# A change to a kernel

A Trainium2 kernel in raw Bass. Each change is traced through the code before it is run; then its result is given, and at the end why.

## The inputs

The reference program's inputs, by name, type and shape:

~~~text
x: float32 [64, 64, 256]
cond_1024: float32 [64, 256]
L0_cond_Wx: float32 [256, 1024]
L0_cond_Wh: float32 [256, 1024]
L0_cond_b: float32 [1024]
L0_ffn_w_gate: float32 [768, 256]
L0_ffn_w_up: float32 [768, 256]
L0_ffn_w_down: float32 [256, 768]
L1_cond_Wx: float32 [256, 256]
L1_cond_Wh: float32 [256, 256]
L1_cond_b: float32 [256]
L1_ffn_router_w: float32 [256, 8]
L1_ffn_router_b: float32 [8]
L1_ffn_sw1: float32 [256, 512]
L1_ffn_sb1: float32 [512]
L1_ffn_sw2: float32 [512, 256]
L1_ffn_sb2: float32 [256]
L1_ffn_rw1: float32 [8, 256, 512]
L1_ffn_rb1: float32 [8, 512]
L1_ffn_rw2: float32 [8, 512, 256]
L1_ffn_rb2: float32 [8, 256]
~~~

## The kernel

This version passes the check below. Parts that the changes do not touch are left out, as marked.

~~~python
from contextlib import ExitStack
import concourse.bass as bass
from concourse import mybir
ALU = mybir.AluOpType
ACT = mybir.ActivationFunctionType
AX = mybir.AxisListType
F32 = mybir.dt.float32
F16 = mybir.dt.float16
I16 = mybir.dt.int16
U16 = mybir.dt.uint16
I32 = mybir.dt.int32
U32 = mybir.dt.uint32
ds = bass.ds
P = 128
N = 64
T = 64
D = 256
KD = D // P
SC = KD * N
TILES = T // 2
GATES = 4 * D
# ... lines 22 to 24 left out
HT = H1 // P
E = 8
SLOTS = E + 1
SUPERS = 8
SUPER_T = T // SUPERS
CH = 4
PAIRS = TILES // 2
NEXT = ((0, 1), (2, 3), (4,), (5,))
RNN_FROM = 5
UP_LEAD = 3
RNN_SLOTS = 3
EARLY = (PAIRS - RNN_FROM) * RNN_SLOTS
LAG = 3
# ... lines 38 to 44 stand in the diff
BLOCKS = CH * IT
WBLK = 32
PIECES = 3 * I0 // P
QMAX = 32767.0
TINY = 1e-12
WS = 256.0
BIAS_SLOTS0 = GATES // P
BIAS_SLOTS1 = D // P
GATE_ORDER = [2, 3, 0, 1, 6, 7, 4, 5]
XRING = 4
AHEAD = XRING - 1
STEPS = 2 * XRING
# ... lines 57 to 65 left out
HALVES = 2
UROWS = HALVES * P
UNITS = T * N * TOP_K // UROWS + E - 1
DUMMY = E - 1
ROW = 2 * D + 2 * (SLOTS + 1)
W_AT = D
DST_AT = D + SLOTS
RING = 4
TURNS = -(-UNITS // RING)
LAST = UNITS - RING * (TURNS - 1)
NOWHERE = 1.0e6
K_DST, K_LANE, K_BASE, K_UNIT = 0, TILES, TILES + HALVES, TILES + HALVES + E
K_TRASH = K_UNIT + UNITS
K_ORDER = K_TRASH + RING * HALVES
K_COLS = K_ORDER + E
def mixed_layers(nc, a, rows_dram, out):
    with ExitStack() as ctx:
        def sb(name, shape, dt):
            return ctx.enter_context(nc.sbuf_tensor(name, shape, dt))
        def sem(name):
            return ctx.enter_context(nc.semaphore(name))
        ps = ctx.enter_context(nc.psum_tensor("ps", [P, 8, 512], F32))
        big = sb("big", [P, BLOCKS * BLOCK], F32)
        big16 = big[:, :].bitcast(F16)
        xn = sb("xn", [P, TILES, D], F32)
# ... lines 91 to 95 left out
        wt_h = sb("wt_h", [P, PIECES, D], F16)
        wt_l = sb("wt_l", [P, PIECES, D], F16)
        rx_h = sb("rx_h", [P, KD * D], F16)
        rx_l = sb("rx_l", [P, KD * D], F16)
        rh_h = sb("rh_h", [P, KD * D], F16)
        rh_l = sb("rh_l", [P, KD * D], F16)
# ... lines 102 to 116 left out
        b1_n = sb("b1_n", [SLOTS * HT, P], F32)
        b1_t = sb("b1_t", [P, SLOTS * HT], F32)
        b2_raw = sb("b2_raw", [3 * SLOTS, D], F32)
        b2_x = sb("b2_x", [3 * SLOTS, D], F16)
# ... lines 121 to 126 left out
        before = sb("before", [P, E, E], F32)
# ... lines 128 to 135 left out
        cond_n = tmp[0:N, 0:D]
# ... lines 137 to 141 left out
        b2_hi = cstate[0:3 * SLOTS, 0:D // 2].bitcast(F16)
# ... lines 143 to 148 left out
        wn = part(4096, PIECES * D).rearrange("p (q c) -> p q c", c=D)
        wx_raw = part(8704, 2048)
        wh_raw = part(10752, 2048)
# ... lines 152 to 177 left out
        def h1(part_, ht):
            at = H1_AT + part_ * 2048 + ht * 512
# ... lines 180 to 193 left out
        tail32 = spare[:, 1424:1424 + RING * HALVES * (SLOTS + 1)].rearrange("p (u h c) -> p u h c", u=RING, h=HALVES)
        xtail = spare[:, 1424:1424 + RING * HALVES * (SLOTS + 1)].bitcast(F16).rearrange("p (u h c) -> p u h c", u=RING, h=HALVES)
        tiles_i = spare[:, 144:144 + E].bitcast(I32)
        fill_i = spare[:, 152:152 + HALVES * E].bitcast(U32)
        dst_i = spare[:, 176:176 + HALVES * RING].bitcast(U32)
# ... lines 199 to 201 left out
        UNIT_AT = H1_AT + 2 * HT * 512
        xrt = [big16[:, UNIT_AT + u * XT:UNIT_AT + (u + 1) * XT] for u in range(RING)]
        H = HT * UROWS
        H1R_AT = UNIT_AT + RING * XT
        h1r = [big16[:, H1R_AT + 2 * u * H:H1R_AT + 2 * (u + 1) * H] for u in range(2)]
        w9t = [big16[0:3 * SLOTS, H1R_AT + c * 512:H1R_AT + (c + 1) * 512] for c in range(SUPERS)]
        hfr = [tmp[:, 2048 + u * H:2048 + (u + 1) * H] for u in range(2)]
        yr = [tmp[:, u * HALVES * D:(u + 1) * HALVES * D] for u in range(RING)]
        reached = spare[:, 640:640 + UNITS * E].rearrange("p (i e) -> p i e", e=E)
        square = spare[:, 1504:1568].rearrange("p (e j) -> p e j", j=E)
        d_cond, d_wx, d_wh, d_b, d_rnn, d_moe_small, d_base = (
            sem(s) for s in ("d_cond", "d_wx", "d_wh", "d_b", "d_rnn", "d_moe_small", "d_base"))
        d_stage = [sem(f"d_stage{i}") for i in range(2)]
        d_x2 = [sem(f"d_x2_{i}") for i in range(4)]
        d_ffn = [sem(f"d_ffn{i}") for i in range(3)]
        d_x = [sem(f"d_x{i}") for i in range(len(X_CHUNKS) - 1)]
# ... lines 218 to 223 stand in the diff
        f_done, ig_done, o_done = sem("f_done"), sem("ig_done"), sem("o_done")
        f_tanh, ig_tanh, o_tanh, c_tanh = sem("f_tanh"), sem("ig_tanh"), sem("o_tanh"), sem("c_tanh")
        fc_done, ig_prod, c_done, hs_done, hmax_done = (
            sem(s) for s in ("fc_done", "ig_prod", "c_done", "hs_done", "hmax_done"))
        x_high, x_low, x_used = sem("x_high"), sem("x_low"), sem("x_used")
        bias_ps, bias_kept, fig_preset, o_preset = (
            sem(s) for s in ("bias_ps", "bias_kept", "fig_preset", "o_preset"))
        x_turned = [sem(f"x_turned{i}") for i in range(XRING)]
        wq_step = sem("wq_step")
        w_tr, wt_hi_done, wt_lo_done = sem("w_tr"), sem("wt_hi_done"), sem("wt_lo_done")
        m_col, m_row, m_top, m_all, m_step = (sem(s) for s in ("m_col", "m_row", "m_top", "m_all", "m_step"))
# ... lines 235 to 251 left out
        table, result_go = sem("table"), sem("result_go")
        u_load = [sem(f"u_load{i}") for i in range(RING)]
        u_turned = [sem(f"u_turned{i}") for i in range(RING)]
        u_out = [sem(f"u_out{i}") for i in range(RING)]
        u_up, u_gelu, u_hi, u_lo, u_down, u_y, u_dst = (
            sem(s) for s in ("u_up", "u_gelu", "u_hi", "u_lo", "u_down", "u_y", "u_dst"))
# ... lines 258 to 269 left out
        TABLE_STEPS = 11 + 16 + HALVES
# ... lines 271 to 286 left out
        def w0_parts():
            for hi, lo, raw, scale in ((wx_h, wx_l, wx_raw, WS), (wh_h, wh_l, wh_raw, WS / 2)):
                hv, lv, rv = (v.rearrange("p (k c) -> p k c", k=KD) for v in (hi, lo, raw))
                for c0, c1, f in ((0, 3 * D, 0.5), (3 * D, 4 * D, 1.0)):
                    yield hv[:, :, c0:c1], lv[:, :, c0:c1], rv[:, :, c0:c1], scale * f
        x_dram = a["x"]
        out_rows = out[0:T * N, :].rearrange("(n j tt) d -> tt n j d", tt=2, n=N)
        block = ctx.enter_context(nc.Block())
        @block.sync
        def _(sp):
            sp.dma_start(cond_n[:, :], a["cond_1024"]).then_inc(d_cond, 16)
            def load_x(i):
                j0, j1 = X_CHUNKS[i:i + 2]
                for tt in range(2):
# ... lines 301 to 307 stand in the diff
                sp.wait_ge(x_low, j + 1)
                if j >= XRING:
                    sp.wait_ge(x_used, j - XRING + 1)
# ... lines 311 to 319 stand in the diff
            load_x(3)
            sp.dma_start(wn[:, 0:IT, :], a["L0_ffn_w_gate"].rearrange("(q p) c -> p q c", p=P)).then_inc(d_ffn[0], 16)
            turn_x(4)
            for j in range(5, 12):
                turn_x(j)
            load_x(4)
            turn_x(12)
            sp.dma_start(wn[:, IT:2 * IT, :], a["L0_ffn_w_up"].rearrange("(q p) c -> p q c", p=P)).then_inc(d_ffn[1], 16)
            turn_x(13)
            sp.dma_start(wn[:, 2 * IT:3 * IT, :].rearrange("p (o s) c -> p o (s c)", o=KD),
                         a["L0_ffn_w_down"].rearrange("(o p) c -> p o c", p=P)).then_inc(d_ffn[2], 16)
            for j in range(14, TILES):
                turn_x(j)
            for dst, name in ((rx_raw, "L1_cond_Wx"), (rh_raw, "L1_cond_Wh")):
                sp.dma_start(dst.rearrange("p (k c) -> p k c", k=KD),
                             a[name].rearrange("(k p) c -> p k c", p=P)).then_inc(d_rnn, 16)
            sp.dma_start(wr_raw[:, :].rearrange("p (k c) -> p k c", k=KD),
                         a["L1_ffn_router_w"].rearrange("(k p) c -> p k c", p=P)).then_inc(d_rnn, 16)
            sp.dma_start(rb_all[:, :], a["L1_ffn_router_b"].rearrange("(a e) -> a e", a=1).broadcast_to([P, E])).then_inc(d_rnn, 16)
            sp.dma_start(consts[:, :], a["consts"]).then_inc(d_const, 16)
            sp.dma_start(b1_n[0:E * HT, :], a["L1_ffn_rb1"].rearrange("e (h c) -> (e h) c", c=P)).then_inc(d_moe_small, 16)
            sp.dma_start(b1_n[E * HT:SLOTS * HT, :], a["L1_ffn_sb1"].rearrange("(h c) -> h c", c=P)).then_inc(d_moe_small, 16)
            for g in range(0, 3 * SLOTS, SLOTS):
                sp.dma_start(b2_raw[g:g + E, :], a["L1_ffn_rb2"]).then_inc(d_moe_small, 16)
                sp.dma_start(b2_raw[g + E:g + SLOTS, :], a["L1_ffn_sb2"].rearrange("(a c) -> a c", a=1)
# ... lines 345 to 347 left out
            def store_base(s):
                sp.wait_ge(added, 2 * s + 3)
                for tt in range(2):
                    sp.dma_start(out_rows[tt, :, 4 * s:4 * s + 4, :],
                                 xn[tt * N:(tt + 1) * N, 4 * s:4 * s + 4, :]).then_inc(d_base, 16)
            def load_part(i):
# ... lines 354 to 358 left out
                if i >= 2:
                    sp.wait_ge(e_lo, i - 1)
                sp.dma_start(stage[i % 2].rearrange("p (k c) -> p k c", k=HT if m else KD), src).then_inc(d_stage[i % 2], 16)
            for n in range(PAIRS):
                if n == RNN_FROM:
                    for early_ in (2, 3):
                        sp.wait_ge(d_x2[early_], 32)
                if n >= RNN_FROM - 1 and n - RNN_FROM + 1 < EARLY_PARTS:
                    load_part(n - RNN_FROM + 1)
                sp.wait_ge(x2_lo, n + 1)
                for dst, src in ((xh_t, x2h[x2_slot(n)]), (xl_t, x2l[x2_slot(n)])):
                    sp.dma_start_transpose(dst[:, 2 * n:2 * n + 2, :, :].rearrange("p j k c -> p (j k) c"),
# ... lines 371 to 373 left out
            for s in range(4):
                store_base(s)
            sp.wait_ge(table, TABLE_STEPS)
            sp.wait_ge(d_dummy, 16)
            for s in range(SUPERS):
                sp.wait_ge(d_rows[s], 128)
            def load(i, u):
                tile = sp.value_load(unit_i[0:1, 1, ds(i, 1)], min_val=0, max_val=E * REGION // UROWS + DUMMY - 1)
                sp.dma_start_transpose(xrt[u].bitcast(I16).rearrange("p (q r) -> p q r", r=UROWS),
                                       rows_dram.rearrange("(a r) c -> a r c", r=UROWS)[
                                           ds(tile, 1), :, 0:2 * D].rearrange("a r c -> (a r) c")).then_inc(u_turned[u], 16)
                sp.dma_start(xtail[:, u, :, :].bitcast(I16),
# ... lines 386 to 392 stand in the diff
            for i in range(E):
                if i < RING:
                    load(i, i)
                else:
                    refill(i // RING, i % RING)
                if i == RING - 1:
                    for s in range(4, SUPERS):
                        store_base(s)
            with sp.Fori(E // RING, TURNS - 1) as g:
                for u in range(RING):
                    refill(g, u)
            for u in range(LAST):
                refill(TURNS - 1, u)
            for u in range(RING):
                sp.wait_ge(u_out[u], OUT0 + 16 * HALVES * (TURNS if u < LAST else TURNS - 1))
        @block.gpsimd
        def _(pool):
            n = 0
            def step(ins):
                nonlocal n
                n += 1
                ins.then_inc(const_step, 1)
# ... lines 415 to 434 left out
            pool.dma_start(rows_dram.rearrange("(a p) c -> p a c", p=P)[:, E * REGION // P:, :],
                           empty.bitcast(I16).unsqueeze(1).broadcast_to([P, DUMMY * HALVES, ROW])).then_inc(d_dummy, 16)
            def to_rows(src, index, done):
                pool.indirect_dma_start(rows_dram[:, :], bass.IndirectOffsetOnAxis(index, 0), src, None,
                                        bounds_check=E * REGION - 1, oob_is_err=False).then_inc(done, 16)
            def superchunk_rows(s, between=None):
                b, first = s // 2, 4 * (s % 2)
# ... lines 442 to 444 left out
                for tt in range(first, first + 4):
                    for j in range(TOP_K):
                        to_rows(rows[:, tt, :].bitcast(I16), row_j[:, b % 2, tt, j:j + 1], d_rows[s])
                    if tt == first + 2 and between is not None:
                        pool.wait_ge(filled, HALVES)
                        fill(between)
            def fill(e):
                for h in range(HALVES):
                    to_rows(empty.bitcast(I16), fill_i[:, h * E + e:h * E + e + 1], d_fill[e])
            for s in range(SUPERS - 1):
                superchunk_rows(s)
            superchunk_rows(SUPERS - 1, 0)
            for e in range(1, E):
                fill(e)
# ... lines 459 to 472 stand in the diff
                                                oob_is_err=True, compute_op=ALU.add).then_inc(u_out[u], 16)
            for u in range(RING):
                pool.dma_start(out[T * N + u * UROWS:T * N + (u + 1) * UROWS, :].rearrange("(h p) d -> p h d", p=P),
                               empty32[:, 0:D].unsqueeze(1).broadcast_to([P, HALVES, D])).then_inc(u_out[u], OUT0)
            pool.wait_ge(table, TABLE_STEPS)
            pool.wait_ge(d_base, 16 * 2 * SUPERS)
            with pool.Fori(0, TURNS - 1) as g:
                results(g, RING)
            results(TURNS - 1, LAST)
        @block.tensor
        def _(pe):
            pe.wait_ge(const_step, 3)
            pe.wait_ge(d_cond, 16)
            for k in range(KD):
                mm = pe.transpose(ps[:, 6, k * N:(k + 1) * N], cond_n[:, k * P:(k + 1) * P], ident[0:N, 0:N])
            mm.then_inc(cond_t, 1)
# ... lines 489 to 491 left out
            def biases(par):
                for bank, s0, s1 in ((0, 0, 2), (2, 2, 6), (4, 6, 8)):
                    mm = pe.matmul(ps[:, bank + par, 0:(s1 - s0) * P], brow0, sel0[:, s0 * P:s1 * P], start=True, stop=False,
                                   skip_group_check=True)
                mm.then_inc(bias_ps, 1)
            def x_part(slot, par, half):
                for s in range(4 * half, 4 * half + 4):
                    g = GATE_ORDER[s]
                    for k in range(KD):
                        cols = slice(k * GATES + g * P, k * GATES + (g + 1) * P)
                        for w, h in ((wx_h, 0), (wx_l, 0), (wx_h, 1)):
                            mm = pe.matmul(gate_ps(par, s), w[:, cols], xt[:, slot, h, k, :], start=False, stop=False,
                                           skip_group_check=True)
                if half:
                    mm.then_inc(x_used, 1)
            def h_part(t, u, par):
                def products(pairs, low):
                    for s, k in pairs:
                        g = GATE_ORDER[s]
                        cols = slice(k * GATES + g * P, k * GATES + (g + 1) * P)
                        for w in ((wh_h,) if low else (wh_h, wh_l)):
                            mm = pe.matmul(gate_ps(par, s)[:, u * N:(u + 1) * N], w[:, cols], hb[:, u, low, k * N:(k + 1) * N],
                                           start=False, stop=low == 1, skip_group_check=True)
                    return mm
# ... lines 516 to 525 left out
            def lstm_turn(i, pieces, last):
                for r in range(STEPS):
# ... lines 528 to 535 left out
                    for n, w in enumerate(pieces):
# ... lines 537 to 539 left out
                        for c in range(4):
                            mm = pe.transpose(ps[:, 6, c * P:(c + 1) * P], wd[:, c * P:(c + 1) * P], ident[:, :])
                        mm.then_inc(w_tr, 1)
# ... lines 543 to 550 left out
            x_part(0, 0, 1)
            pe.wait_ge(prep_v, PREP0)
            lstm_turn(0, (), False)
            with pe.Fori(1, 1 + LATE) as i:
                lstm_turn(i, (i - 1,), False)
            lstm_turn(6, (LATE, LATE + 1), False)
            lstm_turn(7, (LATE + 2, LATE + 3), True)
            def spread(n):
                pe.wait_ge(m_col, n + 1)
                pe.transpose(ps[0:1, 7, 0:P], colmax[:, n:n + 1], ident[:, :]).then_inc(m_row, 1)
                pe.wait_ge(m_top, n + 1)
                pe.matmul(ps[:, 7, 256 + n:257 + n], ones_row[:, :], top[:, n:n + 1],
# ... lines 563 to 569 stand in the diff
                        if first and it < 3 and before_ is not None:
                            pe.wait_ge(before_, BLOCKS + 1 + it)
# ... lines 572 to 577 stand in the diff
                                for w, x in ((wt_h, 0), (wt_l, 0), (wt_h, 1)):
                                    mm = pe.matmul(o, w[:, piece, k * P:(k + 1) * P], r[x][:, k, :, :],
                                                   start=n == 0, stop=n == 5)
                                    n += 1
                        mm.then_inc(pair_done, 1)
                        if first and it == spread_after:
                            for m in maxima:
                                spread(m)
                chunk(0, True)
                with pe.Fori(1, CH) as cc:
                    chunk(cc, False)
            spread(0)
            pe.wait_ge(wt_lo_done, PIECES // 2)
            ffn_pass(0, (pair_free_a, 0), chunk_ready=xq_lo)
# ... lines 592 to 594 left out
            def down_products(cc, j, it):
                pieces = slice(2 * IT + it // 2, 2 * IT + it // 2 + I0 // D + 1, I0 // D)
                cols = slice((it % 2) * P, (it % 2 + 1) * P)
                for h in range(2):
                    for w, x in ((wt_h, 0), (wt_l, 0), (wt_h, 1)):
                        at = (IT * cc + it) * 2 * BLOCK + x * BLOCK + (2 * j + h) * P
                        mm = pe.matmul(ps[:, j, h * D:(h + 1) * D], big16[:, ds(at, P)], w[:, pieces, cols],
                                       start=it == 0 and h == 0 and w is wt_h and x == 0,
                                       stop=it == IT - 1 and x == 1, skip_group_check=True)
                return mm
            def rnn_x(t):
# ... lines 606 to 609 left out
                pe.matmul(ps[:, 4 + t % 2, 0:SC], brow1[:, :], sel1[:, :], start=True, stop=False, skip_group_check=True)
                for o in range(KD):
                    for k in range(KD):
                        cols = slice(k * D + o * P, k * D + (o + 1) * P)
                        for w, v in ((rx_h, xh_t), (rx_l, xh_t), (rx_h, xl_t)):
                            pe.matmul(ps[:, 4 + t % 2, o * N:(o + 1) * N], w[:, cols],
                                      v[:, t // 2, k, t % 2 * N:(t % 2 + 1) * N], start=False, stop=False,
                                      skip_group_check=True)
            def rnn_h(t):
# ... lines 619 to 624 left out
                for low in (0, 1):
                    if low and t:
                        pe.wait_ge(r_lo, t)
                    for o in range(KD):
                        for k in range(KD):
                            cols = slice(k * D + o * P, k * D + (o + 1) * P)
                            for w in ((rh_h,) if low else (rh_h, rh_l)):
                                mm = pe.matmul(ps[:, 4 + t % 2, o * N:(o + 1) * N], w[:, cols], state(low, k),
                                               start=False, stop=low == 1, skip_group_check=True)
                mm.then_inc(r_sum, 1)
# ... lines 635 to 641 left out
            pe.transpose(ps[:, 6, 0:SLOTS * HT], b1_n[:, :], ident[0:SLOTS * HT, 0:SLOTS * HT]).then_inc(b1_tr, 1)
            for it in range(IT):
                pe.wait_ge(o_lo, it + 1)
                for j in range(4):
                    mm = down_products(0, j, it)
                    if it == IT - 1:
                        mm.then_inc(down, 1)
            for n in range(4, PAIRS):
# ... lines 650 to 652 left out
                for it in range(IT):
                    if n % 4 == 0:
                        pe.wait_ge(o_lo, IT * (n // 4) + it + 1)
                    mm = down_products(n // 4, n % 4, it)
                    if it == IT - 1:
                        mm.then_inc(down, 1)
                    if n >= RNN_FROM and it % 2:
                        rnn_step((n - RNN_FROM) * RNN_SLOTS + it // 2)
            def hidden_up(m):
                c, ht = m // 4, m % 4
                use = up_use(m)
                if ht == 0:
# ... lines 665 to 668 left out
                for k in range(KD):
                    for low, v in ((0, xh_t), (1, xh_t), (0, xl_t)):
                        at = E * EXP + low * 1024 + k * H1 + ht * P
                        mm = pe.matmul(ps[:, use % 3, :], big16[:, at:at + P], v[:, 4 * c:4 * c + 4, k, :],
                                       start=n == 0, stop=n == 5)
                        n += 1
                mm.then_inc(up1, 1)
            def hidden_down(m):
                c, ht = m // 4, m % 4
                pe.wait_ge(split_lo, 2 + m + 1)
                if ht == 0:
                    pe.wait_ge(added, 2 * c + 1)
                for tt in range(4):
                    for hp, wp in ((0, 0), (0, 1), (1, 0)):
                        at = E * EXP + 2048 + wp * 1024 + ht * D
                        pe.matmul(ps[:, 3 + tt // 2 * 3, (tt % 2) * D:(tt % 2 + 1) * D],
                                  h1(hp, ht)[:, tt * P:(tt + 1) * P], big16[:, at:at + D],
                                  start=ht == 0 and hp == 0 and wp == 0 and tt % 2 == 0, stop=False,
                                  skip_group_check=True)
                if ht == 3:
                    pe.wait_ge(bank_free, weight_use(c // 2) + 1)
                    for b in range(2):
                        for tt in (2 * b, 2 * b + 1):
                            mm = pe.matmul(ps[:, 3 + b * 3, (tt % 2) * D:(tt % 2 + 1) * D], w9t[c][:, tt * P:(tt + 1) * P],
                                           b2_x[:, :], start=False, stop=True, skip_group_check=True)
                        mm.then_inc(down1, 1)
            def router(b):
# ... lines 696 to 698 left out
                for tt in range(BT):
                    n = 0
                    for k in range(KD):
                        for parts, v in ((2, xh_t), (1, xl_t)):
                            mm = pe.matmul(ps[:, 7, 2 * tt * E:(2 * tt + parts) * E], v[:, BT * b + tt, k, :],
                                           wr[:, k, 0:parts, :], start=n == 0 and tt == 0, stop=n == 3,
                                           skip_group_check=True)
                            n += 1
                mm.then_inc(route, 1)
            def places(b):
                pe.wait_ge(route_c, b + 1)
                pe.matmul(ps[:, 7, PLACE_AT:PLACE_AT + BT * E], tri16[:, :], chosen[:, :, :], start=True, stop=False,
                          skip_group_check=True)
                for back in range(1, BT + 1):
                    mm = pe.matmul(ps[:, 7, PLACE_AT + back * E:PLACE_AT + (BT + 1) * E], ones16[:, :],
                                   chosen[:, 0:BT + 1 - back, :], start=False, stop=back == BT, skip_group_check=True)
                mm.then_inc(placed_sum, 1)
            def row_turn(s, b):
# ... lines 717 to 719 left out
                for t2 in range(2):
                    for part_, v in enumerate((xh_t, xl_t)):
                        for k in range(KD):
                            at = t2 * 512 + part_ * D + k * P
                            mm = pe.transpose(ps[:, use % 3, :].bitcast(F16)[:, at:at + P], v[:, 4 * s + 2 * b + t2, k, :],
                                              ident16[:, :])
                mm.then_inc(row_ps, 1)
            def weight_turn(b):
# ... lines 728 to 731 left out
                for tt in range(BT):
                    mm = pe.transpose(ps[0:3 * SLOTS, use % 3, :].bitcast(F16)[:, tt * P:(tt + 1) * P], w9x[:, tt, :],
                                      ident16[:, :])
                mm.then_inc(w9_tr, 1)
            pe.wait_ge(x2_new, PAIRS - 3)
            pe.wait_ge(b1_ready, 1)
            pe.wait_ge(e_lo, PARTS.index((E, 1)) + 1)
            for m in range(STAGES + LAG):
                t = EARLY + 2 * m
                if m == 1:
                    pe.wait_ge(x2_new, PAIRS)
                if m < STAGES:
                    hidden_up(m)
                if t < T:
# ... lines 746 to 751 stand in the diff
                    row_turn(2 * b, 0)
                    row_turn(2 * b, 1)
                if m in SECOND_AT:
# ... lines 755 to 762 stand in the diff
                    weight_turn(SECOND_AT.index(m))
            pe.wait_ge(e_lo, 2 * SLOTS)
            pe.wait_ge(table, TABLE_STEPS)
            pe.wait_ge(bank_free, STAGES + 5 * SUPERS // 2)
            pe.wait_ge(added, 2 * SUPERS + 1)
            def expert(i):
                return pe.value_load(unit_i[0:1, 0, ds(i, 1)], min_val=0, max_val=E)
            def unit_up(i, g, u, e):
                pe.wait_ge(u_turned[u], 16 * g + 16)
                for ht in range(HT):
                    if ht % 2 == 0 and not (isinstance(i, int) and i < 2):
                        pe.wait_ge(u_gelu, 2 * i - 3 + ht // 2)
                    n = 0
                    for k in range(KD):
                        for low, x in ((0, 0), (1, 0), (0, 1)):
                            at = (x * KD + k) * UROWS
                            mm = pe.matmul(ps[:, 2 * (u % 2) + ht // 2, (ht % 2) * UROWS:(ht % 2 + 1) * UROWS],
                                           big16[:, ds(e * EXP + low * 1024 + k * H1 + ht * P, P)],
                                           xrt[u][:, at:at + UROWS], start=n == 0 and ht % 2 == 0, stop=n == 5,
                                           skip_group_check=True)
                            n += 1
                    if ht % 2:
                        mm.then_inc(u_up, 1)
            def unit_down(i, u, e):
                pe.wait_ge(u_lo, 2 * i + 2)
# ... lines 788 to 802 stand in the diff
                count = LAST if last else RING
                for u in range(count):
                    i = RING * g + u
                    if not (last and u + 1 >= count):
                        then = expert(i + 1)
                        unit_up(i + 1, g + (u + 1) // RING, (u + 1) % RING, then)
                    unit_down(i, u, now)
                    now = then
            units(0, False)
            with pe.Fori(1, TURNS - 1) as g:
                units(g, False)
            units(TURNS - 1, True)
        @block.scalar
        def _(act):
            b0 = a["L0_cond_b"].rearrange("(g c) -> g c", c=P)
            b1 = a["L1_cond_b"].rearrange("(g c) -> g c", c=P)
            for half in range(2):
                at = half * BIAS_SLOTS0
# ... lines 821 to 824 left out
                at = half * BIAS_SLOTS1
                act.dma_start(braw1[at:at + BIAS_SLOTS1, :], b1).then_inc(d_b, 16)
            act.sem_inc(pair_free_a, 3)
# ... lines 828 to 841 left out
            def x_up(j, slot, turn):
                if not (isinstance(turn, int) and turn == 0):
                    act.wait_ge(x_turned[slot], 16 * turn)
                act.activation(xs[:, slot, 0, :], xn[:, ds(j, 1), :].rearrange("p a c -> p (a c)"), ACT.Copy).then_inc(x_high, 1)
            def preset(par, bank, s0, s1, done):
                act.activation(ps[:, bank + par, 0:(s1 - s0) * P], bias_rows[:, s0 * P:s1 * P], ACT.Copy).then_inc(done, 1)
            def lstm_turn(i, pieces, last=False):
                for r in range(STEPS):
# ... lines 850 to 858 left out
                    for n, w in enumerate(pieces):
# ... lines 860 to 862 left out
                        act.activation(wt_h[:, ds(2 * w, 2), :], ps[:, 6, :].rearrange("p (q c) -> p q c", q=2), ACT.Copy,
# ... lines 864 to 867 left out
            act.wait_ge(d_wx, 16)
            for i, (hi, lo, raw, scale) in enumerate(w0_parts()):
                if i == 2:
                    act.wait_ge(d_wh, 16)
# ... lines 872 to 876 left out
            act.sem_inc(fig_preset, 1)
# ... lines 878 to 897 left out
            def blk(p):
                return big[:, ds(p * BLOCK, BLOCK)]
# ... lines 900 to 936 left out
            def o_integers(p, it, first):
                if not first:
# ... lines 939 to 961 left out
            act.activation(b1_t[:, :], ps[:, 6, 0:SLOTS * HT], ACT.Copy).then_inc(b1_ready, 1)
# ... lines 963 to 978 left out
            def gelu_pass(m, low):
                c, ht = m // 4, m % 4
# ... lines 981 to 983 left out
                ins = act.activation((hf[m % 2], h1(0, ht))[low], ps[:, up_use(m) % 3, :], ACT.Gelu, scale=1 / WS,
                                     bias=b1_t[:, HT * E + ht:HT * E + ht + 1])
                if low:
                    ins.then_inc(bank_free, 1)
            def rows_out(s, b):
# ... lines 989 to 991 left out
                first = 4 * (s % 2) + 2 * b
                act.activation(rows[:, first:first + 2, 0:2 * D],
# ... lines 994 to 998 left out
            def weights_out(b):
                act.wait_ge(w9_tr, b + 1)
                for c in (2 * b, 2 * b + 1):
                    ins = act.activation(w9t[c], ps[0:3 * SLOTS, weight_use(b) % 3, :].bitcast(F16)[:, c % 2 * 512:c % 2 * 512 + 512],
                                         ACT.Copy)
                ins.then_inc(bank_free, 1)
            for m in range(STAGES + LAG):
# ... lines 1006 to 1029 left out
            def unit_gelu(i, u):
                e = act.value_load(unit_i[0:1, 0, ds(i, 1)], min_val=0, max_val=E)
                for b in range(2):
# ... lines 1033 to 1035 left out
                    for ht in (2 * b, 2 * b + 1):
                        ins = act.activation(hfr[u % 2][:, ht * UROWS:(ht + 1) * UROWS],
                                             ps[:, 2 * (u % 2) + b, (ht % 2) * UROWS:(ht % 2 + 1) * UROWS], ACT.Gelu,
                                             scale=1 / WS, bias=b1_t[:, ds(HT * e + ht, 1)])
                    ins.then_inc(u_gelu, 1)
            unit_gelu(0, 0)
            def units(g, last):
                count = LAST if last else RING
                for u in range(count):
                    i = RING * g + u
                    if not (last and u + 1 >= count):
                        unit_gelu(i + 1, (u + 1) % RING)
# ... lines 1048 to 1052 left out
        def _(dve):
            dve.sem_inc(pair_free_v, 3)
            dve.sem_inc(prod, 2)
            dve.sem_inc(split_lo, 2)
            dve.sem_inc(added, 1)
            n_prep = 0
            def prep(ins):
                nonlocal n_prep
                n_prep += 1
                ins.then_inc(prep_v, 1)
# ... lines 1063 to 1086 left out
            def x_down(j, slot):
                dve.wait_ge(x_high, j + 1)
                dve.tensor_tensor(xs[:, slot, 1, :], xn[:, ds(j, 1), :].rearrange("p a c -> p (a c)"), xs[:, slot, 0, :],
# ... lines 1090 to 1103 left out
            for i, (hi, lo, raw, scale) in enumerate(w0_parts()):
# ... lines 1105 to 1109 left out
            def lstm_step(t, u, pair):
# ... lines 1111 to 1122 left out
                hi, h = hb[:, 1 - u, 0, :], hs[:, ds(t * SC, SC)]
# ... lines 1124 to 1130 left out
                if u:
                    dve.tensor_reduce(maxes[:, 0, ds(pair, 1)], hs[:, ds((t - 1) * SC, 2 * SC)], AX.X, ALU.max,
                                      apply_absolute_value=True).then_inc(hmax_done, 1)
            def lstm_turn(i, pieces, last=False):
                s16, i16 = blk_s[:, 0, :], blk_s[:, 1, :]
                for r in range(STEPS + 1):
# ... lines 1137 to 1141 left out
                    for n, w in enumerate(pieces):
                        raw = wn[:, ds(2 * w, 2), :].rearrange("p q (b c) -> p (q b) c", c=WBLK)
# ... lines 1144 to 1160 left out
                        if r == at[5]:
                            dve.wait_ge(wt_hi_done, w + 1)
                            dve.scalar_tensor_tensor(out=wt_l[:, ds(2 * w, 2), :],
                                                     in0=ps[:, 6, :].rearrange("p (q c) -> p q c", q=2), scalar=WS,
                                                     in1=wt_h[:, ds(2 * w, 2), :], op0=ALU.mult,
# ... lines 1166 to 1188 left out
            def mstep(ins):
                nonlocal n_step
                n_step += 1
                ins.then_inc(m_step, 1)
# ... lines 1193 to 1223 left out
            def blk(p):
                return big[:, ds(p * BLOCK, BLOCK)]
            def abs_max(out_, in_):
                return dve.tensor_reduce(out_, in_, AX.X, ALU.max, apply_absolute_value=True)
            with dve.Fori(0, CH) as cc:
                for it in range(IT):
                    dve.wait_ge(pair_free_a, 3 + IT * cc + it + 1)
                    abs_max(maxes[:, 1, ds(IT * cc + it, 1)], blk(IT * cc + it)).then_inc(gate_max, 1)
# ... lines 1232 to 1272 left out
            with dve.Fori(0, CH) as cc:
                for it in range(IT):
# ... lines 1275 to 1280 left out
                    abs_max(maxes[:, 1, ds(p, 1)], blk(p)).then_inc(prod_max, 1)
# ... lines 1282 to 1289 left out
            def o_split(p, it):
                dve.wait_ge(o_int, p + 1)
                hi = big16[:, ds(p * 2 * BLOCK, BLOCK)]
                lo = big16[:, ds(p * 2 * BLOCK + BLOCK, BLOCK)]
# ... lines 1294 to 1342 left out
            def link(ins):
                nonlocal n_route
                n_route += 1
                ins.then_inc(route_step, 1)
# ... lines 1347 to 1414 left out
            def row(ins):
                nonlocal n_table
                n_table += 1
                ins.then_inc(table, 1)
                dve.wait_ge(table, n_table)
            cnt, till, lim, over, first, end = (count[:, i, :] for i in range(6))
            unit = consts[:, K_UNIT:K_UNIT + UNITS]
            def table_fills():
# ... lines 1423 to 1425 left out
                row(dve.tensor_copy(first, tiles_i[:, :]))
                row(dve.tensor_scalar(till, first, 1.0, None, ALU.max))
                row(dve.scalar_tensor_tensor(out=lim, in0=till, scalar=float(UROWS), in1=cnt, op0=ALU.mult, op1=ALU.subtract))
                for h in range(HALVES):
# ... lines 1430 to 1434 left out
            def table_ends():
                row(dve.scalar_tensor_tensor(out=key, in0=consts[:, K_ORDER:K_ORDER + E], scalar=-1 / 16, in1=till,
                                             op0=ALU.mult, op1=ALU.add))
                row(dve.tensor_tensor(square, key.unsqueeze(1).broadcast_to([P, E, E]),
                                      key.unsqueeze(2).broadcast_to([P, E, E]), ALU.is_lt))
                row(dve.tensor_tensor(square, square, till.unsqueeze(1).broadcast_to([P, E, E]), ALU.mult))
                row(dve.tensor_reduce(first, square, AX.X, ALU.add))
                row(dve.tensor_tensor(end, first, till, ALU.add))
            def table_experts():
                row(dve.tensor_reduce(lead, till, AX.X, ALU.add))
                row(dve.tensor_scalar(lead, lead, -1.0, float(UNITS), ALU.mult, ALU.add))
                row(dve.tensor_scalar(turned, unit, lead, float(UNITS), ALU.is_lt, ALU.mult))
                row(dve.scalar_tensor_tensor(out=turned, in0=turned, scalar=lead, in1=unit, op0=ALU.subtract, op1=ALU.add))
                row(dve.tensor_tensor(reached, turned.unsqueeze(2).broadcast_to([P, UNITS, E]),
# ... lines 1449 to 1462 stand in the diff
                                             op0=ALU.add, op1=ALU.mult))
                row(dve.scalar_tensor_tensor(out=unit_f[:, 0, :], in0=unit_f[:, 0, :], scalar=REGION / UROWS, in1=turned,
                                             op0=ALU.mult, op1=ALU.add))
                row(dve.tensor_tensor(unit_i[:, 1, :], unit_f[:, 0, :], unit_f[:, 1, :], ALU.subtract))
                assert n_table == TABLE_STEPS, n_table
            for m in range(STAGES + LAG):
                t = EARLY + 2 * m
                if t < T:
                    rnn_low(t)
                if m in BATCH_AT:
                    logits(BATCH_AT.index(m))
# ... lines 1474 to 1478 left out
                    rnn_low(t + 1)
                if m in BATCH_AT:
                    top_two(BATCH_AT.index(m))
                if m - 1 in BATCH_AT:
                    places(BATCH_AT.index(m - 1))
                if m in SECOND_AT:
                    tails(2 * SECOND_AT.index(m) + 1)
                if m == TABLE_AT[0]:
                    table_fills()
                if m == TABLE_AT[1]:
                    table_ends()
# ... lines 1490 to 1495 stand in the diff
                if m in FILL_AT:
                    part_low(EARLY_PARTS + FILL_AT.index(m))
            def unit_split(i, u):
                for b in range(2):
                    n = 2 * i + b
                    cols = slice(b * 2 * UROWS, (b + 1) * 2 * UROWS)
                    dve.wait_ge(u_gelu, n + 1)
                    if b == 0 and not (isinstance(i, int) and i < 2):
                        dve.wait_ge(u_down, i - 1)
                    hi, lo = h1r[u % 2][:, 0:H][:, cols], h1r[u % 2][:, H:2 * H][:, cols]
                    dve.tensor_copy(hi, hfr[u % 2][:, cols]).then_inc(u_hi, 1)
                    dve.wait_ge(u_hi, n + 1)
# ... lines 1508 to 1524 stand in the diff
                for u in range(count):
                    i = RING * g + u
                    if not (last and u + 1 >= count):
                        unit_split(i + 1, (u + 1) % RING)
                    unit_result(i, g, u)
            units(0, False)
            with dve.Fori(1, TURNS - 1) as g:
                units(g, False)
            units(TURNS - 1, True)
_INS = ['x', 'cond_1024', 'L0_cond_Wx', 'L0_cond_Wh', 'L0_cond_b', 'L0_ffn_w_gate', 'L0_ffn_w_up', 'L0_ffn_w_down',
        'L1_cond_Wx', 'L1_cond_Wh', 'L1_cond_b', 'L1_ffn_router_w', 'L1_ffn_router_b', 'L1_ffn_sw1', 'L1_ffn_sb1',
        'L1_ffn_sw2', 'L1_ffn_sb2', 'L1_ffn_rw1', 'L1_ffn_rb1', 'L1_ffn_rw2', 'L1_ffn_rb2']
def kernel(**inputs):
# ... lines 1538 to 1550 left out
    k[:, K_LANE:K_LANE + HALVES] = lanes[:, None] + P * _np.arange(HALVES)
# ... lines 1552 to 1554 left out
    k[:, K_TRASH:K_ORDER] = T * N + lanes[:, None] + P * _np.arange(RING * HALVES)
# ... lines 1556 to 1558 left out
    out = nc.dram_tensor("out_0", (T * N + RING * UROWS, D), F32, kind="ExternalOutput").ap()
    mixed_layers(nc, args, rows, out)
    r = _run(nc, [arrays], core_ids=[0])
    return r.results[0]["out_0"][0:T * N].reshape(N, T, D)
~~~

## The check

Each version is built for the chip and then run in the instruction-level simulator with its race detector on. The run must end, and the outputs must be finite and agree with the reference within bounds. A version can fail by a data race, a semaphore race, a deadlock, NaN or inf, wrong values, a read of memory that it has not written, or a refusal by the build. The simulator fills memory that was never written with NaN and refuses most reads of bytes that still belong to an earlier tile. The race detector takes semaphore waits and drains, with what follows from them, as order. Queue order serves between TensorE's matmuls and transposes, except in the row-tile case below; on another engine it does not order a compute instruction's write after an earlier compute instruction's read, whatever the distance. It also counts as data races, when nothing orders them, two engines on one PSUM bank and 32-partition quadrant, reads included; two matmuls from different row tiles of one tiling mode into one bank and quadrant; and two Pool instructions in which different Q7 cores both read or both write the same 16 partitions, the cores being counted from each operand's start partition. A wait on an engine's compute instruction covers its earlier compute instructions. Most reads of SBUF or PSUM bytes last written under another tensor's name are refused, padding included.

## Change 1, to the kernel above

~~~diff
--- before.py
+++ after.py
@@ -38,7 +38,7 @@
 STAGES = 4 * SUPERS
 BATCH_AT = (0, 4, 9, 16)
 SECOND_AT = (2, 7, 11, 18)
-TABLE_AT = (18, 19, 20, 21)
+TABLE_AT = (18, 19, 21, 22, 23)
 BT = 8
 PLACE_AT = 128
 BLOCK = 1024
@@ -218,6 +218,7 @@
         const_step = sem("const_step")
         cond_t = sem("cond_t")
         prep_v = sem("prep_v")
+        u_half, u_down_a = sem("u_half"), sem("u_down_a")
         h_hi = sem("h_hi")
         h_lo = sem("h_lo")
         w0_hi = sem("w0_hi")
@@ -301,7 +302,7 @@
                     sp.dma_start(xn[tt * N:(tt + 1) * N, j0:j1, :],
                                  x_dram.rearrange("n (j tt) d -> tt n j d", tt=2)[tt, :, j0:j1, :]).then_inc(d_x[i], 16)
             load_x(0)
-            for dst, name, done in ((wx_raw, "L0_cond_Wx", d_wx), (wh_raw, "L0_cond_Wh", d_wh)):
+            def load_gates(dst, name, done):
                 sp.dma_start(dst.rearrange("p (k c) -> p k c", k=KD),
                              a[name].rearrange("(k p) c -> p k c", p=P)).then_inc(done, 16)
             def turn_x(j):
@@ -311,9 +312,11 @@
                 sp.dma_start_transpose(xt[:, j % XRING, :, :, :].rearrange("p h k c -> p (h k) c"),
                                        xs[:, j % XRING, :, :].rearrange("p h d -> p (h d)")
                                        ).then_inc(x_turned[j % XRING], 16)
-            load_x(1)
+            load_gates(wx_raw, "L0_cond_Wx", d_wx)
             turn_x(0)
             turn_x(1)
+            load_gates(wh_raw, "L0_cond_Wh", d_wh)
+            load_x(1)
             load_x(2)
             turn_x(2)
             turn_x(3)
@@ -386,7 +389,7 @@
                              rows_dram.rearrange("(a h p) c -> p a h c", h=HALVES, p=P)[
                                  :, ds(tile, 1), :, 2 * D:ROW].rearrange("p a h c -> p (a h) c")).then_inc(u_load[u], 16)
             def refill(g, u):
-                sp.wait_ge(u_dst, RING * g + u - RING + 1)
+                sp.wait_ge(u_y, RING * g + u - RING + 1)
                 load(RING * g + u, u)
             for e in range(E):
                 sp.wait_ge(d_fill[e], 16 * HALVES)
@@ -459,14 +462,14 @@
             def results(g, count):
                 for u in range(count):
                     i = RING * g + u
-                    pool.wait_ge(u_y, i + 1)
-                    pool.wait_ge(u_dst, i + 1)
                     first = pool.value_load(unit_i[0:1, 2, ds(i, 1)], min_val=0, max_val=UNITS)
                     for s in range(RING):
                         pool.wait_ge(u_out[s], (first + (RING - 1 - s)) // RING * (16 * HALVES) + OUT0)
-                    pool.sem_inc(result_go, 1)
+                    pool.wait_ge(u_dst, i + 1)
                     for h in range(HALVES):
                         at = HALVES * u + h
+                        pool.wait_ge(u_y if h else u_half, i + 1)
+                        pool.sem_inc(result_go, 1)
                         pool.indirect_dma_start(out[:, :], bass.IndirectOffsetOnAxis(dst_i[:, at:at + 1], 0),
                                                 yr[u][:, h * D:(h + 1) * D], None,
                                                 bounds_check=T * N + RING * UROWS - 1,
@@ -563,7 +566,7 @@
                           start=True, stop=True).then_inc(m_all, 1)
             def ffn_pass(first_piece, free, before_=None, maxima=(), chunk_ready=None, spread_after=2):
                 def chunk(cc, first):
-                    if chunk_ready is not None:
+                    if chunk_ready is not None and not first:
                         pe.wait_ge(chunk_ready, 2 * cc + 2)
                     for it in range(IT):
                         pe.wait_ge(free[0], free[1] + 1 + IT * cc + it)
@@ -572,6 +575,8 @@
                         piece = first_piece + it
                         for half in range(2):
                             o = ps[:, 2 * (it % 3) + half, :]
+                            if chunk_ready is not None and first and it == 0:
+                                pe.wait_ge(chunk_ready, half + 1)
                             r = [v[:, :, ds(16 * cc + 8 * half, 8), :] for v in (xh_v, xl_v)]
                             n = 0
                             for k in range(KD):
@@ -746,6 +751,8 @@
                     rnn_step(t)
                 if m in BATCH_AT:
                     router(BATCH_AT.index(m))
+                if m >= LAG:
+                    hidden_down(m - LAG)
                 if m - 1 in BATCH_AT:
                     b = BATCH_AT.index(m - 1)
                     places(b)
@@ -755,8 +762,6 @@
                     b = SECOND_AT.index(m)
                     row_turn(2 * b + 1, 0)
                     row_turn(2 * b + 1, 1)
-                if m >= LAG:
-                    hidden_down(m - LAG)
                 if t + 1 < T:
                     rnn_step(t + 1)
                 if m in SECOND_AT:
@@ -788,15 +793,15 @@
                 if not (isinstance(i, int) and i < 2):
                     pe.wait_ge(u_y, i - 1)
                 n = 0
-                for ht in range(HT):
-                    for hp, wp in ((0, 0), (0, 1), (1, 0)):
-                        for h in range(HALVES):
+                for h, done in enumerate((u_down_a, u_down)):
+                    for ht in range(HT):
+                        for hp, wp in ((0, 0), (0, 1), (1, 0)):
                             at = hp * H + ht * UROWS + h * P
-                            mm = pe.matmul(ps[:, 6 + u % 2, h * D:(h + 1) * D], h1r[u % 2][:, at:at + P],
+                            mm = pe.matmul(ps[:, 4 + 2 * (u % 2) + h, 0:D], h1r[u % 2][:, at:at + P],
                                            big16[:, ds(e * EXP + 2048 + wp * 1024 + ht * D, D)],
-                                           start=n == 0, stop=n >= 11 * HALVES, skip_group_check=True)
+                                           start=n % 12 == 0, stop=n % 12 == 11, skip_group_check=True)
                             n += 1
-                mm.then_inc(u_down, 1)
+                    mm.then_inc(done, 1)
             unit_up(0, 0, 0, expert(0))
             def units(g, last):
                 now = expert(RING * g)
@@ -1449,14 +1454,15 @@
                                       end.unsqueeze(1).broadcast_to([P, UNITS, E]), ALU.is_ge))
                 row(dve.tensor_tensor(begun, turned.unsqueeze(2).broadcast_to([P, UNITS, E]),
                                       first.unsqueeze(1).broadcast_to([P, UNITS, E]), ALU.is_ge))
+            def table_which():
                 row(dve.tensor_tensor(begun, begun, reached, ALU.subtract))
                 row(dve.tensor_tensor(begun, begun, consts[:, K_ORDER:K_ORDER + E].unsqueeze(1).broadcast_to([P, UNITS, E]),
                                       ALU.mult))
                 row(dve.tensor_reduce(unit_f[:, 0, :], begun, AX.X, ALU.add))
                 row(dve.tensor_scalar(unit_f[:, 0, :], unit_f[:, 0, :], -1.0, float(E), ALU.mult, ALU.add))
+            def table_units():
                 row(dve.tensor_tensor(reached, reached, till.unsqueeze(1).broadcast_to([P, UNITS, E]), ALU.mult))
                 row(dve.tensor_reduce(unit_f[:, 1, :], reached, AX.X, ALU.add))
-            def table_units():
                 row(dve.tensor_copy(unit_i[:, 0, :], unit_f[:, 0, :]))
                 row(dve.tensor_scalar(real, unit_f[:, 0, :], float(E), None, ALU.is_lt))
                 row(dve.scalar_tensor_tensor(out=unit_i[:, 2, :], in0=unit_f[:, 1, :], scalar=lead, in1=real,
@@ -1490,6 +1496,8 @@
                 if m == TABLE_AT[2]:
                     table_experts()
                 if m == TABLE_AT[3]:
+                    table_which()
+                if m == TABLE_AT[4]:
                     table_units()
                 if m >= LAG and (m - LAG) % 4 == 3:
                     add_shared((m - LAG) // 4)
@@ -1508,17 +1516,16 @@
                     dve.tensor_tensor(lo, hfr[u % 2][:, cols], hi, ALU.subtract).then_inc(u_lo, 1)
             def unit_result(i, g, u):
                 e = dve.value_load(unit_i[0:1, 0, ds(i, 1)], min_val=0, max_val=E)
-                dve.wait_ge(u_down, i + 1)
                 dve.wait_ge(u_load[u], 16 * g + 16)
                 if not (isinstance(g, int) and g == 0):
                     dve.wait_ge(u_out[u], 16 * HALVES * g + OUT0)
-                for h in range(HALVES):
-                    ins = dve.tensor_scalar(yr[u][:, h * D:(h + 1) * D], ps[:, 6 + u % 2, h * D:(h + 1) * D],
-                                            tail32[:, u, h, ds(e, 1)], None, ALU.mult)
-                ins.then_inc(u_y, 1)
                 dve.tensor_tensor(dst_i[:, HALVES * u:HALVES * (u + 1)],
                                   tail32[:, u, :, SLOTS:SLOTS + 1].rearrange("p h a -> p (h a)"),
                                   consts[:, K_TRASH + HALVES * u:K_TRASH + HALVES * (u + 1)], ALU.min).then_inc(u_dst, 1)
+                for h, done, made in ((0, u_down_a, u_half), (1, u_down, u_y)):
+                    dve.wait_ge(done, i + 1)
+                    dve.tensor_scalar(yr[u][:, h * D:(h + 1) * D], ps[:, 4 + 2 * (u % 2) + h, 0:D],
+                                      tail32[:, u, h, ds(e, 1)], None, ALU.mult).then_inc(made, 1)
             unit_split(0, 0)
             def units(g, last):
                 count = LAST if last else RING
~~~

### Trace

1. The hunks, in order.
- `TABLE_AT` goes from four entries to `(18, 19, 21, 22, 23)`.
- New semaphores `u_half`, `u_down_a`.
- The SP `for` over `wx_raw`/`wh_raw` becomes `load_gates`. The new order is x(0), wx, turns 0 and 1, wh, x(1), x(2).
- `refill` waits on `u_y` instead of `u_dst`.
- Pool `results`: the `u_out` waits move ahead of `u_dst`. `u_half` or `u_y` is waited per half, and `result_go` is raised per half.
- `ffn_pass`: chunk 0 waits on `chunk_ready` per half.
- `hidden_down(m - LAG)` moves ahead of `places` and `row_turn`.
- `unit_down`: h becomes the outer loop, the bank is `4 + 2 * (u % 2) + h`, and each half has its own semaphore.
- `table_experts` is split, adding `table_which`; two rows move into `table_units`.
- DVE `unit_result`: `dst_i` comes first, then each half with its own wait and increment.

2. Table. The `row` calls keep their order: ends at m=19, experts at 21, which at 22, units at 23. None is dropped, so `assert n_table == TABLE_STEPS` holds. `begun` and `real` are not assigned inside the printed functions, so splitting leaves no local name behind. Each row waits for its own `table` count. `begun` now lives to m=22 and `reached` to m=23. `reached` is spare columns 640 up to 640+8*UNITS. `square` at 1504 and the tail at 1424 lie elsewhere for UNITS near 39, and the tail is loaded only after `sp.wait_ge(table, TABLE_STEPS)`. The place of `begun` is in left-out lines.

3. SP start. `turn_x(1)` contains `sp.wait_ge(x_low, 2)`, and of the x and gate loads now only `load_x(0)` and wx precede it. Would tile 1 need `load_x(1)`, or would ACT need wh before splitting tile 1? Either would block SP forever. The first depends on `X_CHUNKS`, the second on where the first `x_up`/`x_down` calls stand; both are left out. The printed ACT line `act.wait_ge(d_wx, 16)` follows the definitions and is served by the load now placed before the turns. Nothing printed shows a cycle. `load_x(1)` and `load_x(2)` both still precede `turn_x(2)`. This remains an unproved point.

4. Chunk 0 of the first FFN pass. Half 0 reads `ds(0, 8)` after `xq_lo >= 1`; half 1 reads `ds(8, 8)` after `>= 2`. The unchanged rule `2 * cc + 2` for 16 indices means two increments per chunk, so one per 8 indices if the producer works in order. The producer is left out. Later `it` values of chunk 0 come after both waits on the same PE queue. Banks 0 and 1 at `it` = 0 still follow the `free` wait. `spread(0)` and `wt_lo_done` precede the pass, and chunks 1 to 3 keep the old wait.

5. `hidden_down` moved. Its banks are 3 and 6; `places` uses 7, and `row_turn` uses `use % 3`, that is 0 to 2. The order of uses among `hidden_up`, `row_turn` and `weight_turn` is unchanged, so the `bank_free` numbering holds.
- Deadlock through `added`? At m=7, `hidden_down(4)` has c=1 and waits for `added >= 3`. `dve.sem_inc(added, 1)` gives 1 and `add_shared(0)` runs in DVE turn 6, fed by `hidden_down(3)` at PE turn 6. Met.
- Through weights? At ht=3, m=4c+6. c=0 at m=6 needs the weight turn of m=2; c=2 at 14 needs 7; c=4 at 22 needs 11; c=6 at 30 needs 18. Met.
- Through `split_lo`? Stage m-3 has to be split without the PE turn-m work now placed later. The stage's `hidden_up` was three turns earlier. DVE `places` comes after `rnn_low(t + 1)` and `top_two` in its turn. The exact split line is left out, but a split at or before 1478 precedes that wait. `logits` before it needs only `router`, which still precedes `hidden_down`. ACT's loop body is left out, so its side cannot be read.

6. `unit_down` arithmetic. HT=4 with three products makes 12 matmuls per half. h=0 has n=0..11 in bank 4 or 6; h=1 has n=12..23 in bank 5 or 7. `start=n % 12 == 0` fires once in each bank, and `stop` fires at 11 and 23. By the Trainium skill's PSUM page a start clears the bits of the whole bank over the quadrants written. Each group now has its own bank, so no sum is cut. The output is 256 fp32, half a bank.

7. Are banks 4 and 5 free at the first unit? They were the L1 RNN's, `ps[:, 4 + t % 2, 0:SC]`. EARLY=33, so t=63 falls at m=15. PE waits for `bank_free` at its total `STAGES + 5 * SUPERS // 2`, which includes ACT's gelu of stage 31, and for `added >= 17`, DVE's last add. Both come after the RNN reads on either engine. `unit_up` keeps to `2 * (u % 2) + ht // 2`, banks 0 to 3. Closed. Banks 6 and 7 are covered by the same waits.

8. Reuse of the down banks. Unit 2 writes bank 4 after `pe.wait_ge(u_y, 1)`. `u_y` now rises on the h=1 `tensor_scalar` of unit 0, after h=0 on DVE, so both bank reads are covered. For unit 17 the wait is 16, naming unit 15, the same parity. While PE fills bank 5, DVE reads bank 4: different banks. `h1r[u % 2]` is rewritten after `u_down >= i - 1`. That count rises on the second half's last matmul, and matmuls complete in program order, so first-half reads are covered too.

9. SP refill. `u_y >= RING*g + u - RING + 1`: at i=4 it is 1. The `dst_i` write precedes both `tensor_scalar` instructions on DVE, so the last of them covers every read of `tail32`. Keeping `u_dst` would have let the tail be overwritten early; `u_y` prevents that. `xrt[0]` was read by `unit_up(0)`, before `unit_down(0)` on PE, and `u_y` follows `u_down`. DVE has passed its `u_load` wait and PE its `u_turned` wait before the next load adds 16, so each sum is unambiguous.

10. `yr` and `dst_i`. For unit 4 DVE waits for `u_out[0] >= 32 + OUT0` before writing `dst_i` and `yr[0]`; that is both DMAs of unit 0 at full count. Pool issues half 0 after `u_dst >= 5` and `u_half >= 5`, and half 1 after `u_y >= 5`. Index and data are both written before use. `u_y` implies `u_half` by DVE order.

11. Moved `u_out` waits. Could Pool wait for units not issued? The value counts the units below `first` in each slot, and `first` is not past i, so they precede on Pool. With `first`=0 every slot needs OUT0, already issued. Can other increments meet a wait? Unit k+4 of a slot adds only after `u_half`, which follows DVE's wait for 32 per finished unit. Counts of successive units in one slot cannot mix. The two halves together make the 32, and only their full sum is ever waited on. Both halves add rows of one unit, as before, behind the same waits for earlier experts.

12. `result_go` now reaches two per unit. No printed line waits on it. The last unit gets both increments from the same loop, and the SP end waits keep their totals.

13. Weighing. The riskiest new access is the write to banks 4 and 5 by the first `unit_down`, closed by `pe.wait_ge(bank_free, STAGES + 5 * SUPERS // 2)`. The early overwrite of the tail is closed by the `u_y` wait in `refill`. What stays open includes the SP start order against the unseen `X_CHUNKS` and initial splits, where a fault would be a deadlock, the unseen `xq_lo` producer, and ACT's left-out loop body. No printed line shows a fault, so a pass is forecast.

Verdict before the run: it passes the check (chance of passing: 77 in 100).

### Result

The version passed the check.

## Why change 1 passed

A near version failed with a data race:

~~~text
RaceCondition: Single-core race (core 0)
WRITE(wt_l) without proper synchronization with prior op READ(wt_l) which is DVE instruction #1125, but this WRITE is only synchronized with DVE instructions through #1124. The current op is SDMA packets on HWDGE queue of SP (qSPDynamicHW) engines 0,1,2,3,4,5,6,7,8,9,10,11,12,13,14,15 (#136 on engine 0).
[cut]
~~~

From that version to this one:

~~~diff
--- before.py
+++ after.py
@@ -390,5 +390,5 @@
                                  :, ds(tile, 1), :, 2 * D:ROW].rearrange("p a h c -> p (a h) c")).then_inc(u_load[u], 16)
             def refill(g, u):
-                sp.wait_ge(u_dst, RING * g + u - RING + 1)
+                sp.wait_ge(u_y, RING * g + u - RING + 1)
                 load(RING * g + u, u)
             for e in range(E):
~~~

In `unit_result` the write of `dst_i` with its `u_dst` increment now comes first. The two `tensor_scalar` instructions that scale by `tail32[:, u, h, ds(e, 1)]` come after it. `xtail` and `tail32` are two views of the same columns of `spare`, and `load` refills them by DMA. In the kernel before the change `u_dst` rose after all tail reads, so `sp.wait_ge(u_dst, ...)` protected them. After the reordering it covers only the `dst_i` read.

The line that keeps this right is `sp.wait_ge(u_y, RING * g + u - RING + 1)`. `u_y` rises on the second half's `tensor_scalar`, and by the check's rule a wait on an engine's compute instruction covers its earlier compute instructions, so all three tail reads precede the refill.

The near version differs only in waiting on `u_dst` there. Its message has an SP queue DMA writing `wt_l`, ordered through DVE #1124 but not after the read #1125. Likely #1124 is the `dst_i` `tensor_tensor` and #1125 the first half's `tensor_scalar`. That `spare` lies in `wt_l` is likely too, since its definition is left out. The deciding rule, that the refill must wait for the last DVE reader of the tail, comes from the code and the message.

On a chip. No chip run of this version is shown, and a pass in the simulator leaves that open.

The trace in hindsight. The forecast was right. Step 9 decided it: it showed that "the last of them covers every read of `tail32`" and that keeping `u_dst` would let the tail be overwritten early, which the near version's run shows. Step 13 ranked the first write to banks 4 and 5 as riskiest, though the near version broke at the tail; it did name the `u_y` wait as well. Steps 3, 4 and 5 leaned on left-out lines: `X_CHUNKS` and the first splits, the `xq_lo` producer, and the ACT loop body. The pass settles these for the check: the new load order does not deadlock, the per-half wait suffices, and the moved `hidden_down` is served.

To carry over. When a change moves a semaphore's increment ahead of other reads of a buffer that a DMA refills, check that the refill waits on the last remaining reader, not on the semaphore that used to be last.
